# Pacing of the row gathers that the retention phase issues from the Pool queue (`Choices.gather` with `apart=True`)

A Trainium2 kernel in raw Bass, reviewed for correctness before it was run.

## The reference

~~~python
import numpy as np
import jax
import jax.numpy as jnp
def _softmax(x, axis=-1):
    return jax.nn.softmax(x, axis=axis)
def _gelu(x):
    return jax.nn.gelu(x, approximate=True)
def _silu(x):
    return jax.nn.silu(x)
def _sigmoid(x):
    return jax.nn.sigmoid(x)
def _layernorm(x, axis=-1, eps=1e-05):
    m = jnp.mean(x, axis=axis, keepdims=True)
    v = jnp.var(x, axis=axis, keepdims=True)
    return (x - m) / jnp.sqrt(v + eps)
def _scatter_add(tgt, idx, src, axis=0):
    return tgt.at[idx].add(src)
def _segment_sum(src, seg, n):
    return jax.ops.segment_sum(src, seg, n)
kernel_name = 'mk_hybrid_d1_jaxref_r8_6d8276'
def setup_inputs(seed: int=0):
    np.random.seed(seed)
    _w = jnp.asarray
    def _L0_attn_a_setup():
        import jax, jax.numpy as jnp
        import numpy as np
        B, T, C = (8, 128, 256)
        def wkv(time_decay, time_first, k, v):
            w = -jnp.exp(time_decay)
            u = time_first
            b, t, c = k.shape
            k_t = jnp.transpose(k, (1, 0, 2))
            v_t = jnp.transpose(v, (1, 0, 2))
            def step(carry, kv):
                p, q, o = carry
                kt, vt = kv
                no = jnp.maximum(o, u + kt)
                A = jnp.exp(o - no)
                Bc = jnp.exp(u + kt - no)
                y = (A * p + Bc * vt) / (A * q + Bc)
                no2 = jnp.maximum(w + o, kt)
                A2 = jnp.exp(w + o - no2)
                B2 = jnp.exp(kt - no2)
                return ((A2 * p + B2 * vt, A2 * q + B2, no2), y)
            init = (jnp.zeros((b, c), k.dtype), jnp.zeros((b, c), k.dtype), jnp.full((b, c), -1e+38, k.dtype))
            _, y = jax.lax.scan(step, init, (k_t, v_t))
            return jnp.transpose(y, (1, 0, 2))
        key = jax.random.key(seed)
        k1, k2, k3, k4, k5 = jax.random.split(key, 5)
        x = jax.random.normal(k1, (B, T, C), dtype=jnp.float32)
        W_rvk = jax.random.normal(k2, (3 * C, C), dtype=jnp.float32) / np.sqrt(C).astype(np.float32)
        W_out = jax.random.normal(k3, (C, C), dtype=jnp.float32) / np.sqrt(C).astype(np.float32)
        time_decay = jax.random.normal(k4, (C,), dtype=jnp.float32) * 0.1
        time_first = jax.random.normal(k5, (C,), dtype=jnp.float32) * 0.1
        return {'x': x, 'W_rvk': W_rvk, 'W_out': W_out, 'time_decay': time_decay, 'time_first': time_first}
    _L0_attn_a_in = _L0_attn_a_setup()
    def _L0_attn_b_setup():
        import jax, jax.numpy as jnp
        import numpy as np
        B, S, HID, QK, H = (2, 256, 256, 256, 16)
        DK, DV = (QK // H, HID // H)
        EPS = 1e-05
        key = jax.random.key(seed)
        ks = jax.random.split(key, 8)
        sd = 1.0 / np.sqrt(HID)
        inp = {'x': jax.random.normal(ks[0], (B, S, HID), jnp.float32), 'wq': jax.random.normal(ks[1], (HID, QK), jnp.float32) * sd, 'bq': jnp.zeros((QK,), jnp.float32), 'wk': jax.random.normal(ks[2], (HID, QK), jnp.float32) * sd, 'bk': jnp.zeros((QK,), jnp.float32), 'wv': jax.random.normal(ks[3], (HID, HID), jnp.float32) * sd, 'bv': jnp.zeros((HID,), jnp.float32), 'wg': jax.random.normal(ks[4], (HID, HID), jnp.float32) * sd, 'bg': jnp.zeros((HID,), jnp.float32), 'wo': jax.random.normal(ks[5], (HID, HID), jnp.float32) * sd, 'bo': jnp.zeros((HID,), jnp.float32), 'gn_w': jnp.ones((HID,), jnp.float32), 'gn_b': jnp.zeros((HID,), jnp.float32), 'gamma': 1.0 - jnp.exp(jnp.linspace(-np.log(32.0), -np.log(512.0), H)).astype(jnp.float32)}
        return inp
    _L0_attn_b_in = _L0_attn_b_setup()
    def _L0_ffn_setup():
        import jax, jax.numpy as jnp
        import numpy as np
        B, T, D = (2, 128, 256)
        E, F, K = (64, 64, 4)
        S, HS = (2, 64 * 4)
        key = jax.random.key(seed)
        ks = jax.random.split(key, 9)
        s = 0.02
        f32 = jnp.float32
        return {'x': jax.random.normal(ks[0], (B, T, D), f32), 'router_w': jax.random.normal(ks[1], (D, E), f32) * s, 'router_bias': jnp.zeros((E,), f32), 'wg': jax.random.normal(ks[2], (E, D, F), f32) * s, 'wu': jax.random.normal(ks[3], (E, D, F), f32) * s, 'wd': jax.random.normal(ks[4], (E, F, D), f32) * s, 'swg': jax.random.normal(ks[5], (S, D, HS), f32) * s, 'swu': jax.random.normal(ks[6], (S, D, HS), f32) * s, 'swd': jax.random.normal(ks[7], (S, HS, D), f32) * s}
    _L0_ffn_in = _L0_ffn_setup()
    _d = {'L0_attn_a_x': _L0_attn_a_in['x'], 'L0_attn_a_W_rvk': _L0_attn_a_in['W_rvk'], 'L0_attn_a_W_out': _L0_attn_a_in['W_out'], 'L0_attn_a_time_decay': _L0_attn_a_in['time_decay'], 'L0_attn_a_time_first': _L0_attn_a_in['time_first'], 'L0_attn_b_wq': _L0_attn_b_in['wq'], 'L0_attn_b_bq': _L0_attn_b_in['bq'], 'L0_attn_b_wk': _L0_attn_b_in['wk'], 'L0_attn_b_bk': _L0_attn_b_in['bk'], 'L0_attn_b_wv': _L0_attn_b_in['wv'], 'L0_attn_b_bv': _L0_attn_b_in['bv'], 'L0_attn_b_wg': _L0_attn_b_in['wg'], 'L0_attn_b_bg': _L0_attn_b_in['bg'], 'L0_attn_b_wo': _L0_attn_b_in['wo'], 'L0_attn_b_bo': _L0_attn_b_in['bo'], 'L0_attn_b_gn_w': _L0_attn_b_in['gn_w'], 'L0_attn_b_gn_b': _L0_attn_b_in['gn_b'], 'L0_attn_b_gamma': _L0_attn_b_in['gamma'], 'L0_ffn_router_w': _L0_ffn_in['router_w'], 'L0_ffn_router_bias': _L0_ffn_in['router_bias'], 'L0_ffn_wg': _L0_ffn_in['wg'], 'L0_ffn_wu': _L0_ffn_in['wu'], 'L0_ffn_wd': _L0_ffn_in['wd'], 'L0_ffn_swg': _L0_ffn_in['swg'], 'L0_ffn_swu': _L0_ffn_in['swu'], 'L0_ffn_swd': _L0_ffn_in['swd']}
    _x0 = _d['L0_attn_a_x']
    _d['L0_attn_a_x'] = jax.random.normal(jax.random.fold_in(jax.random.key(seed), 1), (4, 1024, 256), dtype=_x0.dtype)
    del _x0
    return _d
def reference(L0_attn_a_x, L0_attn_a_W_rvk, L0_attn_a_W_out, L0_attn_a_time_decay, L0_attn_a_time_first, L0_attn_b_wq, L0_attn_b_bq, L0_attn_b_wk, L0_attn_b_bk, L0_attn_b_wv, L0_attn_b_bv, L0_attn_b_wg, L0_attn_b_bg, L0_attn_b_wo, L0_attn_b_bo, L0_attn_b_gn_w, L0_attn_b_gn_b, L0_attn_b_gamma, L0_ffn_router_w, L0_ffn_router_bias, L0_ffn_wg, L0_ffn_wu, L0_ffn_wd, L0_ffn_swg, L0_ffn_swu, L0_ffn_swd):
    def _L0_attn_a_ref(x, W_rvk, W_out, time_decay, time_first):
        import jax, jax.numpy as jnp
        import numpy as np
        B, T, C = (8, 128, 256)
        def wkv(time_decay, time_first, k, v):
            w = -jnp.exp(time_decay)
            u = time_first
            b, t, c = k.shape
            k_t = jnp.transpose(k, (1, 0, 2))
            v_t = jnp.transpose(v, (1, 0, 2))
            def step(carry, kv):
                p, q, o = carry
                kt, vt = kv
                no = jnp.maximum(o, u + kt)
                A = jnp.exp(o - no)
                Bc = jnp.exp(u + kt - no)
                y = (A * p + Bc * vt) / (A * q + Bc)
                no2 = jnp.maximum(w + o, kt)
                A2 = jnp.exp(w + o - no2)
                B2 = jnp.exp(kt - no2)
                return ((A2 * p + B2 * vt, A2 * q + B2, no2), y)
            init = (jnp.zeros((b, c), k.dtype), jnp.zeros((b, c), k.dtype), jnp.full((b, c), -1e+38, k.dtype))
            _, y = jax.lax.scan(step, init, (k_t, v_t))
            return jnp.transpose(y, (1, 0, 2))
        rvk = jnp.einsum('btc,dc->btd', x, W_rvk)
        r, v, k = jnp.split(rvk, 3, axis=-1)
        y = jax.nn.sigmoid(r) * wkv(time_decay, time_first, k, v)
        return jnp.einsum('btc,dc->btd', y, W_out)
    def _L0_attn_b_ref(x, wq, bq, wk, bk, wv, bv, wg, bg, wo, bo, gn_w, gn_b, gamma):
        import jax, jax.numpy as jnp
        import numpy as np
        B, S, HID, QK, H = (2, 256, 256, 256, 16)
        DK, DV = (QK // H, HID // H)
        EPS = 1e-05
        b, s, hid = x.shape
        h = gamma.shape[0]
        dk = wq.shape[1] // h
        dv = hid // h
        q = (x @ wq + bq).reshape(b, s, h, dk).transpose(0, 2, 1, 3)
        k = (x @ wk + bk).reshape(b, s, h, dk).transpose(0, 2, 1, 3)
        v = (x @ wv + bv).reshape(b, s, h, dv).transpose(0, 2, 1, 3)
        idx = jnp.arange(s)
        diff = idx[:, None] - idx[None, :]
        expn = jnp.maximum(diff, 0).astype(x.dtype)
        dmask = jnp.where(diff >= 0, gamma[:, None, None] ** expn, 0.0)
        scores = jnp.einsum('bhnd,bhmd->bhnm', q, k) * dmask
        ret = jnp.einsum('bhnm,bhmv->bhnv', scores, v)
        mean = ret.mean(axis=(2, 3), keepdims=True)
        var = ((ret - mean) ** 2).mean(axis=(2, 3), keepdims=True)
        norm = (ret - mean) * jax.lax.rsqrt(var + EPS)
        norm = norm * gn_w.reshape(h, dv)[None, :, None, :] + gn_b.reshape(h, dv)[None, :, None, :]
        ro = norm.transpose(0, 2, 1, 3).reshape(b, s, hid)
        gate = jax.nn.silu(x @ wg + bg)
        out = gate * ro @ wo + bo
        return out
    def _L0_ffn_ref(x, router_w, router_bias, wg, wu, wd, swg, swu, swd):
        import jax, jax.numpy as jnp
        import numpy as np
        B, T, D = (2, 128, 256)
        E, F, K = (64, 64, 4)
        S, HS = (2, 64 * 4)
        b, t, d = x.shape
        flat = x.reshape(b * t, d)
        n = flat.shape[0]
        logits = flat @ router_w
        scores = jax.nn.softmax(logits, axis=-1)
        _, topk_idx = jax.lax.top_k(logits + router_bias, K)
        topk_scores = jnp.take_along_axis(scores, topk_idx, axis=-1)
        topk_scores = topk_scores / topk_scores.sum(axis=-1, keepdims=True)
        comb = jnp.zeros((n, E), dtype=flat.dtype).at[jnp.arange(n)[:, None], topk_idx].set(topk_scores)
        g = jax.nn.silu(jnp.einsum('nd,edf->nef', flat, wg))
        u = jnp.einsum('nd,edf->nef', flat, wu)
        routed = jnp.einsum('ne,nef,efd->nd', comb, g * u, wd)
        sg = jax.nn.silu(jnp.einsum('nd,sdh->nsh', flat, swg))
        su = jnp.einsum('nd,sdh->nsh', flat, swu)
        shared = jnp.einsum('nsh,shd->nd', sg * su, swd)
        return (routed + shared).reshape(b, t, d)
    x = L0_attn_a_x
    x = x + _L0_attn_a_ref(_layernorm(x, axis=-1), L0_attn_a_W_rvk, L0_attn_a_W_out, L0_attn_a_time_decay, L0_attn_a_time_first)
    x = x + _L0_ffn_ref(_layernorm(x, axis=-1), L0_ffn_router_w, L0_ffn_router_bias, L0_ffn_wg, L0_ffn_wu, L0_ffn_wd, L0_ffn_swg, L0_ffn_swu, L0_ffn_swd)
    x = x + _L0_attn_b_ref(_layernorm(x, axis=-1), L0_attn_b_wq, L0_attn_b_bq, L0_attn_b_wk, L0_attn_b_bk, L0_attn_b_wv, L0_attn_b_bv, L0_attn_b_wg, L0_attn_b_bg, L0_attn_b_wo, L0_attn_b_bo, L0_attn_b_gn_w, L0_attn_b_gn_b, L0_attn_b_gamma)
    x = x + _L0_ffn_ref(_layernorm(x, axis=-1), L0_ffn_router_w, L0_ffn_router_bias, L0_ffn_wg, L0_ffn_wu, L0_ffn_wd, L0_ffn_swg, L0_ffn_swu, L0_ffn_swd)
    return x
_drawn_inputs = setup_inputs
def setup_inputs(seed=0):
    import zlib
    import numpy as np
    out = dict(_drawn_inputs(seed))
    spreads = {'L0_attn_b_bq': (0.0, 0.1),
     'L0_attn_b_bk': (0.0, 0.1),
     'L0_attn_b_bv': (0.0, 0.1),
     'L0_attn_b_bg': (0.0, 0.1),
     'L0_attn_b_bo': (0.0, 0.1),
     'L0_attn_b_gn_w': (1.0, 0.2),
     'L0_attn_b_gn_b': (0.0, 0.1),
     'L0_ffn_router_bias': (0.0, 0.8)}
    factors = {'L0_attn_a_time_decay': 2.845,
     'L0_attn_a_time_first': 3.613,
     'L0_ffn_router_w': 8.0,
     'L0_ffn_wg': 8.0,
     'L0_ffn_wu': 8.0,
     'L0_ffn_wd': 8.0}
    for name, (base, spread) in spreads.items():
        noise = np.random.default_rng([zlib.crc32(name.encode()), seed]).standard_normal(out[name].shape)
        drawn = base * np.exp(spread * noise) if base else spread * noise
        out[name] = jnp.asarray(drawn.astype(out[name].dtype))
    for name, factor in factors.items():
        out[name] = (out[name] * factor).astype(out[name].dtype)
    return out
~~~

## The kernel before

This version passed the check below.

Parts that the change does not touch are left out, as marked.

~~~python
from contextlib import ExitStack
import concourse.bass as bass
from concourse import mybir
P = 128
F32 = mybir.dt.float32
BF16 = mybir.dt.bfloat16
I32 = mybir.dt.int32
U32 = mybir.dt.uint32
ALU = mybir.AluOpType
ACT = mybir.ActivationFunctionType
AX_X = mybir.AxisListType.X
EPS = 1e-5
class Arena:
    def __init__(self, tensor, floats):
        self.tensor, self.floats, self.at = tensor, floats, 0
    def take(self, *shape, at=None):
        n = 1
        for s in shape:
            n *= s
        start = self.at if at is None else at
        assert start + n <= self.floats, (start, n, self.floats)
        if at is None:
# ... lines 23 to 31 left out
class Sems:
# ... lines 33 to 35 left out
    def __call__(self, name):
        if name not in self.known:
            self.known[name] = self.nc.alloc_semaphore(name=f"{self.phase}_{name}")
# ... lines 39 to 58 left out
def time_mix(nc, k, x, w_rvk, w_out, time_decay, time_first):
    B, T, C = x.shape
    TB = T // P
    CH = C // P
    N = 512
    BLK = N // P
    HALVES = B * T // N
    UNITS = HALVES * CH
    RING = 4
    R_MIN = 36.0
    assert T == 2 * N and CH == 2 and BLK == 4 and 2 * C == N
    arena = k.arena
    arena.at = 0
# ... lines 72 to 102 left out
    with ExitStack() as ctx:
        sem = Sems(nc, ctx, "mix")
        rkv = [[ctx.enter_context(nc.psum_tensor(f"mix_{g}{c}", [P, N], F32)) for g in "kvr"] for c in range(2)]
        banks = [ctx.enter_context(nc.psum_tensor(f"mix_{g}", [P, N], F32)) for g in ("tp", "op")]
# ... lines 107 to 129 left out
        def _(act):
# ... lines 131 to 165 left out
                i = n % RING
                if n < UNITS - 1:
                    act.wait_ge(sem("sums_ready"), n + 1)
                else:
                    act.wait_ge(sem("last_sums"), 1)
                steps.link(act.activation(wa[:, i, :], wa[:, i, :], ACT.Ln))
                act.activation(wa[:, i, :], wa[:, i, :], ACT.Exp, scale=-1.0).then_inc(sem("inverse"), 1)
            def normalise(g):
                act.wait_ge(sem("rstd_ready"), g + 1)
                if g >= 2:
                    act.wait_ge(sem("tp_full"), CH * (g - 1))
                for j in range(BLK):
                    act.activation(xn[:, g % 2, j, :], k.res[:, BLK * g + j, :], ACT.Identity,
                                   bias=offset[:, g, j:j + 1], scale=rstd[:, g, j:j + 1]).then_inc(sem("xn_ready"), 1)
            normalise(0)
            copy_transposes(0)
            normalise(1)
            act.wait_ge(sem("leads"), 1)
            copy_transposes(1)
            exps(0)
            for n in range(UNITS + 2):
                if n >= 2:
                    invert(n - 2)
                if n % 2 == 0 and 2 <= n // 2 + 1 < HALVES:
                    copy_transposes(n // 2 + 1)
                if n + 1 < UNITS:
                    exps(n + 1)
                if n % 2 == 0 and n // 2 + 2 < HALVES:
                    normalise(n // 2 + 2)
        @block.tensor
        def _(pe):
            pe.wait_ge(k.const_ready, k.CONSTS)
            def transposes(g):
                for c in range(CH):
                    if g:
                        pe.wait_ge(sem("tp_read"), CH * (g - 1) + c + 1)
                    if g >= 4:
                        pe.wait_ge(sem("op_read"), CH * (g - 4) + c + 1)
                    for j in range(BLK):
                        if c == 0:
                            pe.wait_ge(sem("xn_ready"), BLK * g + j + 1)
                        last = pe.transpose(banks[c][:, j * P:(j + 1) * P], xn[:, g % 2, j, c * P:(c + 1) * P], k.ident[:, :])
                    last.then_inc(sem("tp_full"), 1)
            def project(n):
                g, c = n // CH, n % CH
                pe.wait_ge(sem("tp_read"), CH * (g + 1))
                pk, pv, pr = rkv[n % 2]
                for which, bank, name in ((2, pk, "k"), (0, pr, "r"), (1, pv, "v")):
                    if n >= 2:
                        pe.wait_ge(sem(f"{name}_free"), n - 1)
                    at = which * C + c * P
                    for half in range(CH):
                        last = pe.matmul(bank[:, :], wrvk[:, half, at:at + P], xnt[:, g % 2, half, :],
                                         start=half == 0, stop=half == CH - 1)
                    last.then_inc(sem(f"{name}_ready"), 1)
            def output(g):
                pe.wait_ge(sem("y_ready"), CH * (g + 1))
                for i, bank in enumerate(banks):
                    pe.wait_ge(sem("tp_read"), CH * min(g + 3, HALVES - 1) + i + 1)
                    if g:
                        pe.wait_ge(sem("op_read"), CH * (g - 1) + i + 1)
                    for j in range(2):
                        at = (2 * i + j) * P
                        for half in range(CH):
                            last = pe.matmul(bank[:, j * C:(j + 1) * C], yt[:, g % 2, half, at:at + P], wout[:, half, :],
                                             start=half == 0, stop=half == CH - 1)
                    last.then_inc(sem("op_full"), 1)
            transposes(0)
            pe.wait_ge(sem("w"), 32)
            project(0)
            project(1)
            transposes(1)
            for n in range(UNITS + 3):
                if n + 2 < UNITS:
                    project(n + 2)
                if n % 2 == 1 and (n + 3) // 2 < HALVES:
                    transposes((n + 3) // 2)
                if n % 2 == 0 and n >= 4:
                    output((n - 4) // 2)
        @block.gpsimd
        def _(pool):
            k.make_constants(pool)
            pool.wait_ge(k.const_made, k.CONSTS)
            steps = Chain(pool, sem("pool_steps"))
            def power(g):
                pool.wait_ge(sem("var_ready"), g + 1)
                steps.link(pool.tensor_tensor(rstd[:, g], rstd[:, g], k.minus_half[:, 0:BLK], ALU.pow))
                pool.tensor_tensor(offset[:, g], offset[:, g], rstd[:, g], ALU.mult).then_inc(sem("rstd_ready"), 1)
            for g in range(3):
                power(g)
            for n in range(UNITS):
                if n < UNITS - 1:
                    sums(pool, steps, n).then_inc(sem("sums_ready"), 1)
                if n % 2 == 0 and n // 2 + 3 < HALVES:
                    power(n // 2 + 3)
        @block.vector
        def _(dve):
            dve.memset(r_min, R_MIN).then_inc(sem("setup"), 1)
            for c in range(CH):
                dve.memset(o[:, c, 0:1], -1e38).then_inc(sem("setup"), 1)
                for turn in range(2):
                    dve.memset(p[:, turn, c, 0:1], 0.0).then_inc(sem("setup"), 1)
                    dve.memset(q[:, turn, c, 0:1], 0.0).then_inc(sem("setup"), 1)
            SETUP = 1 + 5 * CH
            steps = Chain(dve, sem("steps"))
            def leads():
                dve.wait_ge(sem("exp_decay"), 1)
                dve.wait_ge(sem("tm"), 32)
                dve.wait_ge(sem("setup"), SETUP)
                steps.step(dve.tensor_scalar(fall, decay, -1.0, None, ALU.mult))
                steps.link(dve.tensor_tensor(lead, first, decay, ALU.subtract))
                steps.link(dve.tensor_scalar(minus_lead, lead, -1.0, None, ALU.mult))
                dve.sem_inc(sem("leads"), 1)
            def statistics(g):
                dve.wait_ge(sem(f"x{g}"), 16)
                for j in range(BLK):
                    steps.step(dve.bn_stats(stats[:, g, j, :], k.res[:, BLK * g + j, :]))
                steps.settled()
                for j in range(BLK):
                    steps.step(dve.bn_aggr(moments[:, g, j, :], stats[:, g, j, :]))
                steps.settled()
                steps.step(dve.tensor_scalar(rstd[:, g], moments[:, g, :, 1], EPS, None, ALU.add))
                steps.link(dve.tensor_scalar(offset[:, g], moments[:, g, :, 0], -1.0, None, ALU.mult))
                dve.sem_inc(sem("var_ready"), 1)
            def differences(n):
                _, h, c = place(n)
                before, after = slice(h * N, (h + 1) * N), slice(h * N + 1, (h + 1) * N + 1)
                pk = rkv[n % 2][0]
                dve.wait_ge(sem("k_ready"), n + 1)
                steps.link(dve.tensor_tensor_scan(o[:, c, after], fall[:, c:c + 1].to_broadcast([P, N]), pk[:, :],
                                                  o[:, c, h * N:h * N + 1], ALU.add, ALU.max))
                dve.scalar_tensor_tensor(delta[:, n % RING, :], pk[:, :], decay[:, c:c + 1], o[:, c, before],
                                         ALU.add, ALU.subtract).then_inc(sem("k_free"), 1)
            def states(n):
                b, h, c = place(n)
                i, after, start = n % RING, slice(h * N + 1, (h + 1) * N + 1), slice(h * N, h * N + 1)
                dve.wait_ge(sem("exp2"), n + 1)
                dve.wait_ge(sem("v_ready"), n + 1)
                steps.step(dve.tensor_tensor(bv2, b2[:, i, :], rkv[n % 2][1][:, :], ALU.mult))
                steps.step(dve.tensor_tensor_scan(q[:, b % 2, c, after], a2[:, i, :], b2[:, i, :], q[:, b % 2, c, start],
                                                  ALU.mult, ALU.add))
                dve.wait_ge(sem("steps"), steps.n - 1)
                dve.sem_inc(sem("v_free"), 1)
                steps.link(dve.tensor_tensor_scan(p[:, b % 2, c, after], a2[:, i, :], bv2, p[:, b % 2, c, start],
                                                  ALU.mult, ALU.add))
                dve.sem_inc(sem("pq_ready"), 1)
            def outputs(n):
                dve.wait_ge(sem("inverse"), n + 1)
                dve.tensor_tensor(yt[:, n // CH % 2, n % CH, :], num[:, n % RING, :], wa[:, n % RING, :], ALU.mult)\
                    .then_inc(sem("y_ready"), 1)
            def add_output(g):
                for j in range(2):
                    dve.wait_ge(sem("op_full"), 2 * g + j + 1)
                    tiles = k.res[:, BLK * g + 2 * j:BLK * g + 2 * j + 2, :]
                    dve.tensor_tensor(tiles, tiles, banks[j][:, :].rearrange("p (j c) -> p j c", c=C), ALU.add)\
                        .then_inc(sem("op_read"), 1)
            statistics(0)
            leads()
            statistics(1)
            statistics(2)
            differences(0)
            for n in range(UNITS + 4):
                if n + 1 < UNITS:
                    differences(n + 1)
                if n % 2 == 1 and (n + 5) // 2 < HALVES:
                    statistics((n + 5) // 2)
                if n < UNITS:
                    states(n)
                if n % 2 == 1 and n >= 5:
                    add_output((n - 5) // 2)
                if 2 <= n < UNITS + 2:
                    outputs(n - 2)
                if n == UNITS - 1:
                    sums(dve, steps, n).then_inc(sem("last_sums"), 1)
            dve.wait_ge(sem("op_read"), 2 * HALVES)
class Slots:
    TAIL = 8
    NOWHERE = 32768
    def __init__(self, nc, tokens, width, experts, choices):
        self.tiles = tokens * choices // P + experts
        self.pairs = tokens * choices
        assert self.pairs <= self.NOWHERE
        self.x = [nc.dram_tensor(f"slots_x{turn}", (self.tiles * P, width + tail), F32, kind="Internal").ap()
                  for turn, tail in ((1, 0), (2, self.TAIL))]
        self.y = nc.dram_tensor("slots_y", (self.tiles * P, width), F32, kind="Internal").ap()
        self.y_of = nc.dram_tensor("pairs_y", (self.pairs, width), F32, kind="Internal").ap()
        self.expert = nc.dram_tensor("slots_expert", (self.tiles,), I32, kind="Internal").ap()
class Choices:
    def __init__(self, k, sem, ring, transfers, first=0):
        self.k, self.sem, self.ring, self.transfers, self.first = k, sem, ring, transfers, first
        self.G, self.K = ring.shape[1], ring.shape[2]
    def free(self, engine, t):
        if t - self.first >= self.G:
            engine.wait_ge(self.sem("added"), 2 * self.K * ((t - self.first - self.G) // 2 + 1))
    def gather(self, pool, t, apart=False):
        self.free(pool, t)
        for i in range(self.K):
            pool.indirect_dma_start(out=self.ring[:, t % self.G, i, :], in_=self.k.slots.y, out_offset=None,
                                    in_offset=bass.IndirectOffsetOnAxis(ap=self.k.slot[:, t, i:i + 1], axis=0))\
                .then_inc(self.sem(f"in{t % self.G}"), 16)
            if apart and i % 2 == 1:
                pool.wait_ge(self.sem(f"in{t % self.G}"), 16 * (self.K * ((t - self.first) // self.G) + i + 1))
    def load(self, sp, t):
        self.free(sp, t)
        rows = self.k.slots.y_of.rearrange("(t p i) d -> t p i d", p=P, i=self.K)
        sp.dma_start(self.ring[:, t % self.G], rows[t]).then_inc(self.sem(f"in{t % self.G}"), 16)
    def add_pair(self, dve, pair, turn, place):
        for i in range(self.K):
            self.add_part(dve, pair, turn, place, i)
    def add_part(self, dve, pair, turn, place, i):
        k = self.k
        for j in range(2):
            if i == 0:
                dve.wait_ge(self.sem(f"in{place + j}"), 16 * self.transfers * turn + 16 * self.transfers)
            else:
                dve.wait_ge(self.sem("added"), 2 * self.K * (pair - self.first // 2) + 2 * i + j - 1)
            tile = one_tile(k.res, 2 * pair + j)
            weight = k.gate[:, bass.ds(2 * pair + j, 1), i:i + 1].rearrange("p o i -> p (o i)")
            dve.scalar_tensor_tensor(tile, self.ring[:, place + j, i, :], weight, tile, ALU.mult, ALU.add)\
                .then_inc(self.sem("added"), 1)
    def settled(self, dve, pairs):
        dve.wait_ge(self.sem("added"), 2 * self.K * (pairs - self.first // 2))
def experts(nc, k, phase, turn, scatters, early, sum_tiles, router_w, router_bias, w_gu, w_d, sw_gu, sw_d, out=None):
    NT, D = k.res.shape[1], k.res.shape[2]
    E = router_w.shape[1]
    F = w_d.shape[1]
    K = 4
    KH = D // P
    BLK = 4
    N = BLK * P
    NB = NT // BLK
    SH = sw_d.shape[0] // P
    NX = k.slots.tiles
    slots = k.slots
    x_slots = slots.x[scatters]
    FB = early
    FFN_LATER = range(FB, NB)
    W = x_slots.shape[1]
    arena = k.arena
    arena.at = 0
    TRING, LRING, HRING = 4, 3, SH + 2
    xn = arena.take(NT, W)
    XN_END = arena.at
    sgu = arena.take(KH, 2 * SH * P)
    SGU_END = arena.at
    chosen = arena.take(BLK * E // 2).bitcast(BF16)
    biased = arena.take(BLK, E)
    place = arena.take(BLK, E)
    newer = arena.take(BLK, E)
    picked = arena.take(BLK * K, E)
    ends = arena.take(NB, E)
    hot = [arena.take(BLK * K * E // 2).bitcast(BF16).rearrange("p (t e) -> p t e", e=E) for _ in range(LRING)]
    logit = [arena.take(BLK, E) for _ in range(LRING)]
    xnt = [arena.take(KH, N)]
    assert arena.at <= E * D
    wd = arena.take(E, D, at=0)
    arena.at = E * D
    wgu = arena.take(KH, E, 2 * F)
    slot, gate = k.slot, k.gate
    expert_row = arena.take(NX).bitcast(I32)
    at_experts = arena.at
    rstd = arena.take(NB, BLK)
    offset = arena.take(NB, BLK)
    if FFN_LATER:
        at_experts = arena.at
    count = arena.take(2, E)
    over = arena.take(E).bitcast(I32)
    rows = arena.take(2, E).bitcast(I32)
    fresh = arena.take(E)
    since = arena.take(E)
    shift = arena.take(E)
    place_of = arena.take(E)
    rows_of = arena.take(E)
    moved = arena.take(E)
    slot_f = arena.take(BLK * K)
    row = arena.take(BLK * K).bitcast(I32)
    within = arena.take(BLK * K).bitcast(I32)
    odd = arena.take(BLK * K).bitcast(I32)
    gate_max = arena.take(NT)
    gate_sum = arena.take(NT)
    tile_no = arena.take(2)
    tile_expert = arena.take(2)
    tile_expert_i = arena.take(2).bitcast(I32)
    sd = arena.take(SH, D)
    rw = arena.take(KH, E)
    bias = arena.take(BLK, E)
    stats = arena.take(BLK, 6)
    moments = arena.take(NB, BLK, 2)
    best = arena.take(BLK, 8)
    which = arena.take(BLK, 8).bitcast(U32)
    choices_of = arena.take(BLK, K)
    xnt += [arena.take(KH, N) for _ in range(TRING - 1)]
    sg = arena.take(2, N)
    sht = arena.take(HRING, N)
    assert arena.at <= k.ZERO_AT
    arena.at = at_experts
    XRING, XTRING, YRING, RING = (8, 2, 4, 8) if scatters else (6, 3, 4, 8)
    xin = arena.take(XRING, 2, W)
    xt = arena.take(XTRING, 2 * KH * P)
    weights = arena.take(3, 2, KH, 2 * F)
    sig = arena.take(2, 2 * P)
    ht = arena.take(3, 2 * P)
    wd_pair = arena.take(3, D)
    ytile = arena.take(YRING, 2, D)
    if scatters:
        every_expert = arena.take(NX).bitcast(I32)
        hits = arena.take(4, K)
        target = arena.take(4)
        goes_to = every_expert
    elif out is None:
        assert arena.at <= k.ZERO_AT + 64
    G = 8
    if sum_tiles:
        arena.at = 0
        chosen_y = arena.take(G, K, D)
        late_sgu = arena.take(KH, 2 * SH * P)
        late_sd = arena.take(SH, D)
        late_xn = arena.take(max(len(FFN_LATER), 1), BLK, D)
        late_xnt = arena.take(2, KH * N).rearrange("p r (h n) -> p r h n", n=N)
        GRING, LATE_HRING = 3, 2 * SH
        late_sg = arena.take(GRING, N)
        late_sht = arena.take(LATE_HRING, N)
        assert arena.at <= E * D + 2 * KH * E * F
    AHEAD = 3
    LANDED = 16 * BLK * K
    WD_LOADS = NB + 2
    assert 1 <= FB < NB - AHEAD + 2
    with ExitStack() as ctx:
        sem = Sems(nc, ctx, phase)
        wide = [ctx.enter_context(nc.psum_tensor(f"{phase}_wide{i}", [P, 2, N], F32)) for i in range(2)]
        narrow = [ctx.enter_context(nc.psum_tensor(f"{phase}_narrow{i}", [P, N], F32)) for i in range(4)]
        tp = narrow[0][:, :]
        down_ps = narrow[1][:, :].rearrange("p (j d) -> p j d", d=D)
        lg = narrow[2][:, 0:BLK * E].rearrange("p (j e) -> p j e", e=E)
        ranks = narrow[3][:, :].rearrange("p (j e) -> p j e", e=E)
        gate_ps = [wide[i][:, 0, :] for i in range(2)]
        up_ps = [wide[i][:, 1, :] for i in range(2)]
        def tp_of(n, h):
            return narrow[1][:, :] if n == 0 and h else tp
        handed = {"slots": sem("slots_handed"), "y": sem("y_handed")}
        def hand_over(engine, what):
            engine.sem_inc(handed[what], 1)
            engine.wait_ge(handed[what], 5)
        def route_sync(sp):
            sp.dma_start(rw, router_w.rearrange("(h p) n -> p h n", p=P)).then_inc(sem("rw"), 16)
            for j in range(BLK):
                sp.dma_start(bias[:, j, :], router_bias.rearrange("(o e) -> o e", o=1).to_broadcast([P, E]))\
                    .then_inc(sem("rw"), 16)
            sp.dma_start(sgu, sw_gu.rearrange("(h p) n -> p h n", p=P)).then_inc(sem("shared_w"), 16)
            sp.dma_start(sd, sw_d.rearrange("(j p) n -> p j n", p=P)).then_inc(sem("shared_w"), 16)
            sp.dma_start(wgu, w_gu.rearrange("(h p) e n -> p h e n", p=P)).then_inc(sem("wgu"), 16)
            def load_down(first, end):
                sp.dma_start(wd[0:F, first:end], w_d[first:end].rearrange("e f d -> f e d")).then_inc(k.wd_in, 16)
            assert XN_END % D == 0 and SGU_END % D == 0
            for n in range(NB):
                if n == NB - 2:
                    sp.wait_ge(sem("tile_expert"), 1)
                    sp.dma_start(slots.expert.rearrange("(p j) -> p j", j=2), tile_expert_i[0:NX // 2])\
                        .then_inc(sem("expert_out"), 16)
                    sp.wait_ge(sem("expert_out"), 16)
                    sp.dma_start(expert_row[0:1], slots.expert.rearrange("(o n) -> o n", o=1)).then_inc(sem("expert_in"), 16)
                if n == NB - 1:
                    sp.wait_ge(sem("gu_full"), SH * FB)
                    load_down(XN_END // D, SGU_END // D)
                    sp.wait_ge(sem("picks_done"), NB)
                    load_down(SGU_END // D, E)
                sp.wait_ge(sem(f"landed{n}"), LANDED)
                load_down(BLK * n * W // D, BLK * (n + 1) * W // D)
            sp.wait_ge(sem("expert_in"), 16)
            sp.wait_ge(sem("wgu"), 16)
            hand_over(sp, "slots")
        def route_tensor(pe):
            def transposes(n, h):
                pe.wait_ge(sem("xn_done"), BLK * (n + 1))
                if n:
                    pe.wait_ge(sem("tp_read"), KH * n + h)
                for j in range(BLK):
                    last = pe.transpose(tp_of(n, h)[:, j * P:(j + 1) * P], xn[:, BLK * n + j, h * P:(h + 1) * P],
                                        k.ident[:, :])
                last.then_inc(sem("tp_full"), 1)
            def logits(n):
                pe.wait_ge(sem("tp_read"), KH * (n + 1))
                if n:
                    pe.wait_ge(sem("lg_copied"), n)
                for j in range(BLK):
                    for h in range(KH):
                        last = pe.matmul(lg[:, j, :], xnt[n % TRING][:, h, j * P:(j + 1) * P], rw[:, h, :],
                                         start=h == 0, stop=h == KH - 1)
                last.then_inc(sem("lg_full"), 1)
            def rank(n):
                pe.wait_ge(sem("chosen_ready"), n + 1)
                if n:
                    pe.wait_ge(sem("ranks_read"), n)
                pe.matmul(ranks[:, 0:BLK, :], k.tri_bf[:, :], chosen[:, :], start=True, stop=False, skip_group_check=True)
                for back in range(1, BLK):
                    pe.matmul(ranks[:, back:BLK, :], k.ones_bf[:, :], chosen[:, 0:(BLK - back) * E],
                              start=False, stop=back == BLK - 1, skip_group_check=True)
                for j in range(BLK):
                    last = pe.matmul(ranks[:, BLK, :], k.ones_bf[:, :], chosen[:, j * E:(j + 1) * E],
                                     start=j == 0, stop=j == BLK - 1, skip_group_check=True)
                last.then_inc(sem("ranked"), 1)
            def gate_up(n, j):
# ... lines 568 to 726 left out
        def route_vector(dve):
# ... lines 728 to 827 left out
            def name_pages():
                HALF = NX // 2
# ... lines 830 to 891 left out
        NP = NX // 2
        HIDDEN, DOWN = 2, 4
        Y_LANDED = 32 if scatters else 16
# ... lines 895 to 1049 left out
        def experts_vector(dve):
# ... lines 1051 to 1088 left out
            for s in range(HIDDEN, NP + DOWN + 1):
                if s > DOWN:
                    keep_y(s - DOWN - 1)
                if scatters and s < NP:
                    gate_up(s)
                    if s % 2:
# ... lines 1095 to 1105 left out
        PAIRS = BLK // 2
        LATE = len(FFN_LATER)
        SUMMED = sum_tiles // 2
# ... lines 1109 to 1216 left out
        def sum_vector(dve):
# ... lines 1218 to 1227 left out
            def add_down(m, half):
# ... lines 1229 to 1231 left out
                dve.tensor_tensor(tiles, tiles, down_ps[:, :, :], ALU.add).then_inc(sum_sem("down_read"), 1)
            assert FB == 6 and PAIRS == 2
            if scatters:
                for pair in range(SUMMED):
# ... lines 1236 to 1284 left out
def retention(nc, k, w_qk, w_vg, w_o, b_q, b_k, b_vg, b_o, gn_w, gn_b, gamma, batches, zeroes):
    B = batches
    NT, D = k.res.shape[1], k.res.shape[2]
    TB = NT // B
    HEADS = gamma.shape[0]
    DH = D // HEADS
    CH = D // P
    HC = HEADS // CH
    GR = 4
    BLK = 4
    N = BLK * P
    T = TB * P
    H = TB // BLK
    COUNT = float(T * DH)
    assert DH * 2 * GR == P and H == 2 and CH == 2
    arena = k.arena
    arena.at = 0
# ... lines 1302 to 1332 left out
    W = 3 * P + 1
# ... lines 1334 to 1342 left out
    G = 4
    chosen_y = arena.take(G, k.gate.shape[2], D)
    assert arena.at <= k.ZERO_AT
    powers_dram = nc.dram_tensor("gamma_powers", (HEADS, W), F32, kind="Internal").ap()
    with ExitStack() as ctx:
        sem = Sems(nc, ctx, "ret")
        choices = Choices(k, sem, chosen_y, k.gate.shape[2], first=TB)
        def bank(name):
            return ctx.enter_context(nc.psum_tensor(f"ret_{name}", [P, N], F32))
# ... lines 1352 to 1358 left out
        LOADS = 4
        TP_TURN = TB + H
# ... lines 1361 to 1364 left out
        UP_TURN = TB - 1
        PJ_T = 3 * CH
        PJ_USES = PJ_T + BLK // 2
# ... lines 1368 to 1373 left out
        RT_TURN = TB + 2 + TB // 2
        block = ctx.enter_context(nc.Block())
        @block.sync
        def _(sp):
# ... lines 1378 to 1407 left out
            PAIRS = NT // 2
# ... lines 1409 to 1536 left out
        def _(act):
# ... lines 1538 to 1575 left out
            def chunks(b, last_one=False):
                for j in range(TB):
                    keep_keys(b, j)
                    if j:
                        keep_output(b, j - 1)
                    if j >= TB - 2 and not last_one:
                        normalise(b + 1, 0, range(2 * (j - TB + 2), 2 * (j - TB + 2) + 2))
                keep_output(b, TB - 1)
# ... lines 1584 to 1613 left out
        def _(pool):
# ... lines 1615 to 1657 left out
            for t in range(2):
                choices.gather(pool, TB + t, apart=True)
            pool.wait_ge(sem("decay"), 16 * 4 * CH)
            for h in range(H):
# ... lines 1662 to 1665 left out
            def gather(b, tiles):
                for t in tiles:
                    choices.gather(pool, TB * b + t, apart=True)
            for b in range(B - 1):
                add_output_bias(b)
# ... lines 1671 to 1688 left out
        def _(dve):
# ... lines 1690 to 1811 left out
            def chunks(b, last_one=False):
                parts = [(0, 1), (2, 3), (4, 5), (6,), (7,)] + [()] * (TB - 5)
                for j in range(TB):
                    chunk(b, j, () if last_one else parts[j])
                    if j == 4 and not last_one:
                        statistics(b + 1, 0)
            dve.wait_ge(sem("w_o"), 16 * LOADS)
# ... lines 1819 to 1837 left out
class Kept:
    CONSTS = 7
    def __init__(self, nc, ctx):
        def sb(name, shape, dt):
            return ctx.enter_context(nc.sbuf_tensor(name, shape, dt))
# ... lines 1843 to 1850 left out
        self.const_made = ctx.enter_context(nc.semaphore("const_made"))
        self.const_ready = ctx.enter_context(nc.semaphore("const_ready"))
# ... lines 1853 to 1856 left out
        self.wd_in = ctx.enter_context(nc.semaphore("wd_in"))
        self.slots_zeroed = ctx.enter_context(nc.semaphore("slots_zeroed"))
# ... lines 1859 to 1893 left out
def kernel(**inputs):
# ... lines 1895 to 1899 left out
    D = g[a + "x"].shape[-1]
# ... lines 1901 to 1927 left out
    aps = {n: nc.dram_tensor(n, v.shape, mybir.dt.from_np(v.dtype), kind="ExternalInput").ap()
           for n, v in arrays.items()}
    out = nc.dram_tensor("out", arrays["x"].shape, F32, kind="ExternalOutput").ap()
# ... lines 1931 to 1933 left out
~~~

## The change

In the retention phase, the Pool engine gathers the four chosen expert rows of each token tile from `slots.y` into a ring of four tiles, and `apart=True` spaces these indirect DMAs out. The old pacing issued two gathers, then waited until both had landed. The new pacing is a sliding window: after each gather but the first, Pool waits only for the count that stands for the gathers before it. The newest transfer can then overlap the issue of the next one, and Pool no longer idles on a tile's last gather.

~~~diff
--- before.py
+++ after.py
@@ -362,10 +362,10 @@
         for i in range(self.K):
             pool.indirect_dma_start(out=self.ring[:, t % self.G, i, :], in_=self.k.slots.y, out_offset=None,
                                     in_offset=bass.IndirectOffsetOnAxis(ap=self.k.slot[:, t, i:i + 1], axis=0))\
                 .then_inc(self.sem(f"in{t % self.G}"), 16)
-            if apart and i % 2 == 1:
-                pool.wait_ge(self.sem(f"in{t % self.G}"), 16 * (self.K * ((t - self.first) // self.G) + i + 1))
+            if apart and i:
+                pool.wait_ge(self.sem(f"in{t % self.G}"), 16 * (self.K * ((t - self.first) // self.G) + i))
     def load(self, sp, t):
         self.free(sp, t)
         rows = self.k.slots.y_of.rearrange("(t p i) d -> t p i d", p=P, i=self.K)
         sp.dma_start(self.ring[:, t % self.G], rows[t]).then_inc(self.sem(f"in{t % self.G}"), 16)
~~~

## The check

The check is the build for the chip, then a run in the instruction-level simulator with its race detector on. The run must end, and the outputs must be finite and agree with the reference within bounds. The ways it can end:

A. it passes
B. a data race: two accesses to the same memory (SBUF, PSUM or DRAM) that nothing orders, a PSUM bank conflict among them
C. a semaphore race: a wait that different increments can meet, or an increment or clear that is not ordered with a wait and can change what the wait sees
D. deadlock or hang: instructions wait on each other for ever, whether the build finds the cycle, the simulator stops, or the run times out
E. NaN or inf turns up in an output or on the way
F. wrong values: finite, but they differ from the reference by more than the check allows
G. a read of memory that was never written or still holds another tile's data, or an access out of bounds
H. the build refuses the kernel: no space, an operand or instruction that the hardware rules do not allow, or a check of the builder such as low-precision accumulation
I. the chip stops the program with an error

## The review, before the run

The change touches one wait in `Choices.gather`. In the code shown, only retention passes `apart=True`, with `first=TB`, `K = 4` and `G = 4`. With `TB = 8` and `NT = 32`, tiles 8 to 31 are gathered, four DMAs each, over semaphores `in0` to `in3`.

**Semaphore counts in the changed wait (least trusted).** Take tile 8, turn 0, on `in0`.
- Old: gathers 0 and 1 were issued, then `wait_ge(in0, 32)`. Gathers 2 and 3 followed, then `wait_ge(in0, 64)`. Each wait asked for every increment issued so far, so only one set of increments could meet it.
- New: gathers 0 and 1 are issued, then `wait_ge(in0, 16)`. After gather 2 the wait is 32 of a possible 48. After gather 3 it is 48 of a possible 64.

At the first new wait, two DMAs that each add 16 to the same semaphore are in flight, and nothing orders their completions. The value 16 can come from gather 0, from gather 1, or from a mix. The Trainium skill's page "DMA: Bandwidth & Descriptors" says a software-generated DMA posts +1 from each of 16 engines. It also says that two DMAs in flight on one semaphore can satisfy a wait meant for the first. Eight increments from each gather already make 16. The later waits are ambiguous in the same way. There are three such waits per tile, so about 72 over 24 tiles.

Sharing the Pool queue does not close this, since the same page says DMAs on one queue or engine are not ordered in completion.

The other DMA waits that can be seen avoid this form. `x{g}` and `landed{n}` have one semaphore per group. `tm` and `w` wait for 32, `decay` for `16 * 4 * CH`, and `w_o` for `16 * LOADS`, all written as totals. The new wait is the only visible partial count with several DMAs outstanding.

**Data in the ring: safe.** Pool's wait guards no data. DVE reads `self.ring[:, place + j, i, :]` only after `16 * transfers * turn + 16 * transfers`, the full 64 of that turn. That wait is unchanged and not ambiguous.

**Ring and semaphore reuse: safe.** `free` holds tile `t` until `added` reaches `2 * K * ((t - first - G) // 2 + 1)`. For tile 12 that is 8, meaning tiles 8 and 9 are fully added. DVE has by then seen all 64 of `in0`, so turns do not mix. Base counts `K * ((t - first) // G)` are right.

**Missing final wait: safe for data.** One gather may still be in flight when Pool leaves the call, and up to three before the next tile's first wait. Destinations differ in `i` or in ring slot. DVE's full wait covers the last tile, and `slot` and `slots.y` are only read here.

**Deadlock: none found.** Each wait asks for 16 less than has been issued, and `free` is unchanged.

**Shapes, indices, numerics: unchanged.** The gather's operands, offsets and dtypes are the same, and the order of additions is fixed by `added`.

**Queue load: minor.** At most three gathers are outstanding, while the path without `apart` issues four per tile with no pacing.

The remaining question is whether the race detector objects to a wait that only throttles. A detector that checks whether a wait's threshold has one possible set of increments objects whatever data follows. One that takes completions on a single Pool queue as ordered would let it pass.

Chances: A 21%, B 4%, C 70%, D 2%, E 0%, F 1%, G 1%, H 1%, I 0%.

Forecast: C.

## The result

The version failed with a semaphore race.

~~~text
SemaphoreRace: Pool (I-13248) waits for semaphore $146 ret_in0 >= 16, which can be met by Pool (I-13242) (incremented it to 16) and also by Pool (I-13245) (incremented it to 32): on hardware the wait may pass after either.
~~~

## The repair

A later version passed the same check. Against the failing version:

~~~diff
--- before.py
+++ after.py
@@ -354,35 +354,40 @@
     def __init__(self, k, sem, ring, transfers, first=0):
         self.k, self.sem, self.ring, self.transfers, self.first = k, sem, ring, transfers, first
         self.G, self.K = ring.shape[1], ring.shape[2]
     def free(self, engine, t):
         if t - self.first >= self.G:
             engine.wait_ge(self.sem("added"), 2 * self.K * ((t - self.first - self.G) // 2 + 1))
     def gather(self, pool, t, apart=False):
         self.free(pool, t)
         for i in range(self.K):
+            before = self.K * (t - self.first) + i - 2
+            if apart and before >= 0:
+                turn, place = divmod(before // self.K, self.G)
+                pool.wait_ge(self.sem(f"in{(self.first + place) % self.G}_{i % 2}"),
+                             16 * (self.K // 2 * turn + before % self.K // 2 + 1))
             pool.indirect_dma_start(out=self.ring[:, t % self.G, i, :], in_=self.k.slots.y, out_offset=None,
                                     in_offset=bass.IndirectOffsetOnAxis(ap=self.k.slot[:, t, i:i + 1], axis=0))\
-                .then_inc(self.sem(f"in{t % self.G}"), 16)
-            if apart and i:
-                pool.wait_ge(self.sem(f"in{t % self.G}"), 16 * (self.K * ((t - self.first) // self.G) + i))
+                .then_inc(self.sem(f"in{t % self.G}_{i % 2}"), 16)
     def load(self, sp, t):
         self.free(sp, t)
         rows = self.k.slots.y_of.rearrange("(t p i) d -> t p i d", p=P, i=self.K)
-        sp.dma_start(self.ring[:, t % self.G], rows[t]).then_inc(self.sem(f"in{t % self.G}"), 16)
+        sp.dma_start(self.ring[:, t % self.G], rows[t]).then_inc(self.sem(f"in{t % self.G}_0"), 16)
     def add_pair(self, dve, pair, turn, place):
         for i in range(self.K):
             self.add_part(dve, pair, turn, place, i)
     def add_part(self, dve, pair, turn, place, i):
         k = self.k
         for j in range(2):
             if i == 0:
-                dve.wait_ge(self.sem(f"in{place + j}"), 16 * self.transfers * turn + 16 * self.transfers)
+                for parity in range(min(self.transfers, 2)):
+                    transfers = self.transfers // 2 if self.transfers > 1 else 1
+                    dve.wait_ge(self.sem(f"in{place + j}_{parity}"), 16 * transfers * turn + 16 * transfers)
             else:
                 dve.wait_ge(self.sem("added"), 2 * self.K * (pair - self.first // 2) + 2 * i + j - 1)
             tile = one_tile(k.res, 2 * pair + j)
             weight = k.gate[:, bass.ds(2 * pair + j, 1), i:i + 1].rearrange("p o i -> p (o i)")
             dve.scalar_tensor_tensor(tile, self.ring[:, place + j, i, :], weight, tile, ALU.mult, ALU.add)\
                 .then_inc(self.sem("added"), 1)
     def settled(self, dve, pairs):
         dve.wait_ge(self.sem("added"), 2 * self.K * (pairs - self.first // 2))
 def experts(nc, k, phase, turn, scatters, early, sum_tiles, router_w, router_bias, w_gu, w_d, sw_gu, sw_d, out=None):
~~~

## Which parts matter

Each of these was run through the same check:

- only the part of the repair at lines 363 to 367 (from `pool.indirect_dma_start(out=self.ring[:, t % self.G, i, :], in_=self.k`) of the failing version: deadlocked ("DeadlockException: Deadlock detected! / simulate(): machine quiescent with 33 timeline(s) still parked — deadlock: /   core 0 I-11447: parked on SemWait { wait: SyncWait { sync_type: semaphore, id: 189, ant_name: Some("moe1_sum_in0"), wait_mode: sem_ge_imm, wait_value: Some(64), wait_reg: None }, receive_overhead_ns: 7 }")
- only the part of the repair at lines 371 to 371 (from `sp.dma_start(self.ring[:, t % self.G], rows[t]).then_inc(self.sem(f"in`) of the failing version: failed with a semaphore race, as before
- only the part of the repair at lines 379 to 379 (from `dve.wait_ge(self.sem(f"in{place + j}"), 16 * self.transfers * turn + 1`) of the failing version: deadlocked ("DeadlockException: Deadlock detected! / simulate(): machine quiescent with 21 timeline(s) still parked — deadlock: /   core 0 I-11447: parked on SemWait { wait: SyncWait { sync_type: semaphore, id: 181, ant_name: Some("moe1_sum_in0_0"), wait_mode: sem_ge_imm, wait_value: Some(32), wait_reg: None }, receive_overhead_ns: 11 }")
- the repair without its part at lines 363 to 367 (from `pool.indirect_dma_start(out=self.ring[:, t % self.G, i, :], in_=self.k`) of the failing version: deadlocked ("DeadlockException: Deadlock detected! / simulate(): machine quiescent with 21 timeline(s) still parked — deadlock: /   core 0 I-11447: parked on SemWait { wait: SyncWait { sync_type: semaphore, id: 181, ant_name: Some("moe1_sum_in0_0"), wait_mode: sem_ge_imm, wait_value: Some(32), wait_reg: None }, receive_overhead_ns: 11 }")
- the repair without its part at lines 371 to 371 (from `sp.dma_start(self.ring[:, t % self.G], rows[t]).then_inc(self.sem(f"in`) of the failing version: deadlocked ("DeadlockException: Deadlock detected! / simulate(): machine quiescent with 33 timeline(s) still parked — deadlock: /   core 0 I-15264: parked on SemWait { wait: SyncWait { sync_type: semaphore, id: 142, ant_name: Some("moe2_sum_added"), wait_mode: sem_ge_imm, wait_value: Some(8), wait_reg: None }, receive_overhead_ns: 0 }")
- the repair without its part at lines 379 to 379 (from `dve.wait_ge(self.sem(f"in{place + j}"), 16 * self.transfers * turn + 1`) of the failing version: deadlocked ("DeadlockException: Deadlock detected! / simulate(): machine quiescent with 33 timeline(s) still parked — deadlock: /   core 0 I-11447: parked on SemWait { wait: SyncWait { sync_type: semaphore, id: 189, ant_name: Some("moe1_sum_in0"), wait_mode: sem_ge_imm, wait_value: Some(64), wait_reg: None }, receive_overhead_ns: 7 }")

## Why

**The fault.** The failing version's wait in `Choices.gather` asks for less than the DMAs in flight will add:

`if apart and i:`
`pool.wait_ge(self.sem(f"in{t % self.G}"), 16 * (self.K * ((t - self.first) // self.G) + i))`

All four gathers of a tile add 16 to one semaphore, `in{t % self.G}`. After gather `i` is issued, this turn's increments total `16 * (i + 1)`, but the wait asks for `16 * i`.

**The message.** On `ret_in0`, a threshold of 16 arises only at `i = 1` in turn 0. With 32 tiles and 4 batches, `first = TB = 8`, and retention's visible gathers start at tile `TB`. Tile 8 is the only tile with `t % 4 == 0` and `t - first < 4`, so the wait is tile 8's first.

- I-13242 is gather 0 (to 16).
- I-13245 is gather 1 (to 32).
- I-13248 is the wait.

Pool issues both gathers before the wait, and nothing orders their completions. Either one can bring the semaphore to 16. The old wait, 32 after two gathers, needed both and had one meaning. By the same arithmetic the waits for 32 of 48 and 48 of 64 are ambiguous too, but the run stopped at the first.

**What cures it.** The repair gives even and odd gathers separate semaphores, `in{t % self.G}_{i % 2}`. Before gather `i` it waits for the gather two places earlier.

- Tile 8, `i = 2`: `before = 0`, wait `in0_0 >= 16`. Only gather 0 has been issued on it.
- Tile 9, `i = 0`: `before = 2`, wait `in0_0 >= 32`. Gathers 0 and 2 have been issued.
- Tile 12, `i = 2`: `before = 16`, turn 1, place 0, wait `in0_0 >= 48`. Two gathers of tile 8 and one of tile 12 have been issued.

Each threshold equals everything issued on that semaphore, so this is a cure and not a silencing. At most two paced gathers are in flight, one per parity.

Within this part, the split does the work. Moving the wait without splitting would still ask for 16 of 32 on `in0` (not run). Splitting while keeping the wait after the gather should also be unambiguous, by reading (not run). The move extends pacing over the tile boundary.

**What the other parts do.** The lines in `load` and `add_part` follow the new names.

- Only lines 363–367, or the repair without 379: DVE's wait in `add_part` stays on `moe1_sum_in0 >= 64`. The gathers that should feed it now increment `in0_0` and `in0_1`. The awaited name gets no increment, so this is no cycle.
- Only 379, or the repair without 363–367: the reverse. The wait is for `moe1_sum_in0_0 >= 32`, and the gathers still increment `in0`.
- Only 371: the race as before, so `load` has no part in it.
- The repair without 371: the run gets past the retention race and parks in the `moe2_sum` phase. There `load` still increments the old name. In DVE's code the wait for `in…_0` stands before the operation that increments `added`, so DVE stalls there. A wait for `moe2_sum_added >= 8`, in the form of `free` or `settled`, then waits for DVE. The message names only the latter wait; DVE's stall is read from the code.

The two runs that change `gather` without `add_part` deadlock in the earlier phase, so they say nothing about the race. The passing full repair and the run without 371 do.

**Not settled.** No run separates the semaphore split from the moved wait, and no run shows whether the new pacing gains time.

## On a chip

The ambiguity is real on a chip: the Trainium skill's page "DMA: Bandwidth & Descriptors" says two DMAs in flight on one semaphore can meet a wait meant for the first, since each adds 1 from each of 16 engines. By the code, though, this wait only paces Pool, and the ring is read only after the full count of the turn, so the harm to expect is loose pacing rather than wrong values. No hardware run is shown.

## The review in hindsight

The forecast was right. The deciding step was counting increments issued against the threshold at the first changed wait: "two DMAs that each add 16 to the same semaphore are in flight, and nothing orders their completions". The message names exactly that wait, with 16 and 32. Separating data safety from the meaning of the wait also held: the ring was guarded, and the check still failed.

One count is wrong. "At most three gathers are outstanding", like "up to three before the next tile's first wait", does not follow from the waits. Each tile ends on a wait that is 16 short of the full count, so, counted in whole gathers, it may leave one behind. `free` does not wait for tiles 9 to 11, where `t - first < G`. By the waits printed, before tile 11's first wait tiles 8, 9 and 10 may each have one in flight and tile 11 has issued two, which makes five. Counted in whole gathers, the bound of three follows for tiles 8 and 9 but not for tiles 10 and 11; where the increments of several gathers mix, more may be unfinished even there. This did not affect the forecast.

## What to carry to other kernels

When a wait on a DMA semaphore is loosened, compare its threshold with the sum of all increments issued on that semaphore before it. If the threshold is smaller and needs only part of what two or more DMAs in flight on that semaphore will add, different completions can meet it; the check refused such a wait here although it guards no data. To keep two transfers in flight and wait for only one of them, give each its own semaphore, and check that every threshold equals all that was issued on it by then. When a semaphore is renamed, change every incrementer and every waiter in all phases that share the helper: here four partial renames deadlocked in `moe1_sum`, before the race could be reached, and one deadlocked in `moe2_sum`, after it.
